# A change to a kernel

A Trainium2 kernel in raw Bass. Each change is traced through the code before it is run; then its result is given, and at the end why.

## The inputs

The reference program's inputs, by name, type and shape:

~~~text
L0_attn_x: float32 [1, 2048, 128]
L0_attn_q_w: float32 [128, 128]
L0_attn_k_w: float32 [128, 128]
L0_attn_v_w: float32 [128, 128]
L0_attn_o_w: float32 [128, 128]
L0_attn_o_b: float32 [128]
L0_attn_unity_scale: float32 []
L0_ffn_W_exp: float32 [128, 512]
L0_ffn_b_exp: float32 [512]
L0_ffn_up_weights: float32 [9, 256, 2, 2]
L0_ffn_up_bias: float32 [512]
L0_ffn_down_weights: float32 [9, 256, 2, 2]
L0_ffn_W_con: float32 [512, 128]
L0_ffn_b_con: float32 [128]
L0_ffn_down_bias: float32 [128]
~~~

## The kernel

This version passes the check below. Parts that the changes do not touch are left out, as marked.

~~~python
from contextlib import ExitStack
import numpy as np
import concourse.bass as bass
from concourse import mybir
F32 = mybir.dt.float32
I32 = mybir.dt.int32
BF16 = mybir.dt.bfloat16
ACT = mybir.ActivationFunctionType
ALU = mybir.AluOpType
AX = mybir.AxisListType
P = 128
S = 2048
NT = S // P
QB = 512
NB = S // QB
TB = QB // P
HID = 512
NC = HID // P
STAGES = 9
NH = 16
D = 8
G = 4
NG = NH // G
STRIDE = 4
LOCAL = 8
KEYS = S // STRIDE
NCH = KEYS // P
PARTS = 3
PROD = PARTS * PARTS * D
# ... lines 30 to 50 stand in the diff
    out_t = out[0].rearrange("(t p) f -> p t f", p=P)
    ctx = ExitStack()
    with ctx:
        def sb(name, shape, dt=F32):
# ... lines 55 to 67 stand in the diff
        UPW = sb("up_folded", [P, HID])
        WT = sb("w_exp_t_sb", [P, NC, P])
        WUP = sb("up_near_sb", [P, UPN])
        WUF = sb("up_far_sb", [P, HID])
        WDN = sb("down_stages_sb", [P, DNN])
        DNW = sb("down_folded", [P, NC, P])
        WCON = sb("w_con_sb", [P, NC, P])
        ARENA = sb("probs_all", [P, 10 * SC])
        BEX = sb("b_exp_sb", [P, NC])
        UBC = sb("up_bias_sb", [P, NC])
        BUP = sb("bias_up", [P, NC])
        ONE = sb("ones", [P, P])
        YB = sb("ffn_bias", [P, 2, P])
        OBB = sb("o_bias", [P, P])
        STAT = sb("stats", [P, NT, 6])
        MV = sb("mean_var", [P, NT, 2])
        VE = sb("var_eps", [P, NT])
# ... lines 85 to 91 stand in the diff
        VW = sb("v_w_sb", [P, P])
        OW = sb("o_w_sb", [P, P])
        UN = sb("unity_sb", [P, 1])
        SG = sb("sigm", [P, 4])
        QK = [ARENA[:, o:o + 2 * QB] for o in (0, 2 * QB)]
# ... lines 97 to 109 stand in the diff
        NM = sb("norms", [64, NB])
        NX = sb("norms_max", [64, 1])
        FLT = sb("bound_row", [1, 64])
        FLP = sb("bound_products", [1, NH + 1])
        FLAG = sb("bounded", [1, 1], mybir.dt.int32)
# ... lines 115 to 125 stand in the diff
        MXL = sb("max_local", [P, NH, TB])
        MX = sb("neg_max", [P, NH, TB])
        MT = sb("neg_max_t", [NH * TB, P])
        MR = sb("neg_max_rest", [NH * TB, P])
        MP = sb("neg_max_parts", [NH * TB, PARTS, P], BF16)
        PS = ctx.enter_context(nc.psum_tensor("ps", [P, 8, 512], F32))
# ... lines 132 to 137 left out
        v_zero = sem("v_zero")
        v_ones = sem("v_ones")
        ld_c = sem("ld_c")
        ld_b = sem("ld_b")
        zero_set = sem("zero_set")
        pads_out = sem("pads_out")
# ... lines 144 to 158 left out
        g_ready = sem("g_ready")
# ... lines 160 to 166 left out
        qkv_ps = sem("qkv_ps")
        qk_ready = sem("qk_ready")
        v_ready = sem("v_ready")
        split = sem("split")
        ks_out = [sem(f"ks_out{b}") for b in range(NB)]
# ... lines 172 to 178 stand in the diff
        sq_done = sem("sq_done")
        nm_ps = sem("nm_ps")
# ... lines 181 to 189 left out
        ld_q = [sem(f"ld_q{g}") for g in range(NG)]
        s_ps = sem("s_ps")
        p_ready = sem("p_ready")
        pv_half = sem("pv_half")
        o_ps = sem("o_ps")
        o_sb = sem("o_sb")
        ot_ps = sem("ot_ps")
        o_den = sem("o_den")
        o_ctx = sem("o_ctx")
        ct_ps = sem("ct_ps")
        ct_sb = sem("ct_sb")
        op_ps = sem("op_ps")
        x2_done = sem("x2_done")
# ... lines 203 to 209 stand in the diff
            out, size = [], n
            while size <= NC * HID:
                out.append(ARENA[:, at:at + size])
                at += size
# ... lines 214 to 219 stand in the diff
        def _(sp):
            sp.dma_start(WUP[:, :], up_near).then_inc(ld_up, 16)
            sp.dma_start(X[:, 0:TB, :], x_t[:, 0:TB, :]).then_inc(ld_x[0], 16)
            sp.dma_start(WDN[:, :], dn_w).then_inc(ld_dn, 16)
            sp.dma_start(X[:, TB:NT, :], x_t[:, TB:NT, :]).then_inc(ld_x[1], 16)
            sp.dma_start(WCON[:, :, :], w_con.rearrange("(c p) d -> p c d", p=P)).then_inc(ld_wc, 16)
            sp.dma_start(QW[:, :], q_w).then_inc(ld_c, 16)
            sp.dma_start(KW[:, :], k_w).then_inc(ld_c, 16)
            sp.dma_start(VW[:, :], v_w).then_inc(ld_c, 16)
# ... lines 229 to 233 left out
            sp.dma_start(MK[:, :], mask_k).then_inc(ld_c, 16)
            sp.dma_start(MQ[:, :, :], mask_q).then_inc(ld_c, 16)
# ... lines 236 to 258 stand in the diff
                    sp.dma_start(KL[i * PARTS * D:(i + 1) * PARTS * D, g, :, :], keys).then_inc(done, 16)
            def load_max(it, g, done):
                sp.dma_start(QS[PROD:ROWS, g, :, :],
                             m_st[:, it, G * g * TB:(G * g + G) * TB, :].rearrange("i (h t) c -> i h (t c)", h=G)
                             ).then_inc(done, 16)
# ... lines 264 to 302 stand in the diff
                    sp.wait_ge(ld_q[g], 16 * SLOT_LOADS)
# ... lines 304 to 310 stand in the diff
                    for g in range(NG):
                        load_q(it, g, ld_mq)
                        load_k(it, g, ld_mq)
# ... lines 314 to 317 left out
                for g in range(NG):
                    load_q(0, g, ld_mq)
                    load_k(0, g, ld_mq)
                    load_max(0, g, ld_mq)
            sp.end_ifs()
# ... lines 323 to 331 stand in the diff
                    load_q(it, g, ld_q[g])
# ... lines 333 to 353 stand in the diff
                    pool.wait_ge(nm_ps, b)
                pool.tensor_tensor(SQ[:, :], QK[b % 2], QK[b % 2], ALU.mult).then_inc(sq_done, 1)
        @block.tensor
        def _(pe):
            def transpose_block(b):
# ... lines 359 to 361 left out
                for t in range(TB):
                    mm = pe.transpose(PS[:, 0, t * P:(t + 1) * P], XN[:, b % 2, t, :], ID[:, :])
                mm.then_inc(xt_ps, 1)
            def ffn_up(b, chunks=range(NC)):
# ... lines 366 to 372 stand in the diff
                    pe.matmul(PS[:, 1 + c, :], UPW[:, c * P:(c + 1) * P], XT[:, :], start=True, stop=True).then_inc(h_ps, 1)
            pe.wait_ge(one_set, 1)
            pe.wait_ge(ld_uf, 16 * NC)
            for r in range(NC):
                mm = pe.matmul(PS[:, (6, 7, 4, 5)[r], :], ONE[32 * r:32 * r + 1, :], WUF[32 * r:32 * r + 1, :], start=True, stop=True)
            mm.then_inc(wbc, 1)
            pe.wait_ge(ld_wt, 16)
            for c in range(NC):
                pe.wait_ge(up_fold, STAGES - 2 + c + 1)
                mm = pe.matmul(PS[:, 1, :], WT[:, c, :], UPB[-1][:, c * HID:(c + 1) * HID], start=(c == 0), stop=(c == NC - 1))
            mm.then_inc(upw_ps, 1)
            pe.wait_ge(ld_un, 16 * 3)
            for j in range(NC):
                for c in range(NC):
                    mm = pe.matmul(PS[:, 7, j:j + 1], UPB[-1][:, c * HID + j * P:c * HID + (j + 1) * P], BEX[:, c:c + 1],
                                   start=(c == 0), stop=(c == NC - 1))
            mm.then_inc(bup_ps, 1)
# ... lines 390 to 395 left out
            for j in range(NC):
                for c in range(NC):
                    mm = pe.matmul(PS[:, 6, j * P:(j + 1) * P], DNB[-1][:, c * HID + j * P:c * HID + (j + 1) * P], WCON[:, c, :],
                                   start=(c == 0), stop=(c == NC - 1))
            mm.then_inc(dnw_ps, 1)
            def ffn_down(b):
                if b == 0:
                    pe.wait_ge(dnw_sb, 1)
                pe.wait_ge(g_ready, NC * (b + 1))
                if b % NB:
                    pe.wait_ge(y_done, b)
                for t in range(TB):
                    for c in range(NC):
                        mm = pe.matmul(PS[:, 5, t * P:(t + 1) * P], GH[:, c, t * P:(t + 1) * P], DNW[:, c, :],
                                       start=(c == 0), stop=(c == NC - 1))
                mm.then_inc(y_ps, 1)
            def turn_rows(b):
                pe.wait_ge(qx_ready, b + 1)
# ... lines 414 to 431 stand in the diff
                if b:
                    pe.wait_ge(nm_step, b)
                for c in range(2):
                    mm = pe.matmul(PS[32 * c:32 * c + 32, 7, :], HS[:, :], SQ[:, QB * c:QB * (c + 1)], start=True, stop=True,
                                   skip_group_check=True)
                mm.then_inc(nm_ps, 1)
# ... lines 438 to 451 left out
                    qkv(b - 1)
            norm_sums(NB - 1)
# ... lines 454 to 466 stand in the diff
                            if n >= 2:
                                pe.wait_ge(mx_red, n - 1)
# ... lines 469 to 471 left out
                            if j < NG:
                                for h in range(G):
                                    mm = pe.matmul(PS[:, half + h, :], QS[0:PROD, j, h, t * P:(t + 1) * P],
                                                   KS[0:PROD, :, G * j + h, :], start=True, stop=True)
                            else:
                                for c in range(2):
                                    pe.matmul(PS[:, half + c, 0:8 * WIN], IDB[:, :],
                                              MQ[:, TB * it + t:TB * it + t + 1, :].to_broadcast([P, 8, WIN]),
                                              start=True, stop=False, skip_group_check=True)
                                    for h in range(8):
                                        hh = 8 * c + h
                                        for w in range(2):
                                            q0 = t * P + w * W
                                            k0 = (2 * t + w) * WSTEP
                                            mm = pe.matmul(PS[w * W:(w + 1) * W, half + c, h * WIN:(h + 1) * WIN],
                                                           QS[0:PROD, hh // G, hh % G, q0:q0 + W],
                                                           KL[0:PROD, hh // G, hh % G, k0:k0 + WIN],
                                                           start=False, stop=(h == 7), skip_group_check=True)
                            mm.then_inc(mx_ps, 1)
                    pe.wait_ge(mx_step, 2 * (it + 1))
# ... lines 492 to 498 stand in the diff
                if it or k >= 3:
                    pe.wait_ge(p_ready, NSTEP * NG * it + k - 2 if k >= 3 else NSTEP * NG * it)
                b0 = 2 * (k % 3)
                if s < 8:
                    pair, h = s // G, s % G
                    for c in range(2):
                        ch = 2 * pair + c
# ... lines 506 to 516 stand in the diff
                if pair == 0 and c == 0:
                    pe.wait_ge(p_ready, NSTEP * n + 4)
                    if n:
# ... lines 520 to 550 stand in the diff
            def project(it):
                pe.wait_ge(ct_sb, it + 1)
                for t in range(TB):
                    mm = pe.matmul(PS[:, 7, t * P:(t + 1) * P], CTT[:, t * P:(t + 1) * P], OW[:, :], start=True, stop=True)
                mm.then_inc(op_ps, 1)
            for it in range(NB):
                for g in range(NG):
                    before = (it, g - 1) if g else (it - 1, NG - 1) if it else None
                    pe.wait_ge(ld_q[g], 16 * SLOT_LOADS * (it + 1))
# ... lines 560 to 570 stand in the diff
                        if s == 6:
                            values(it, g, 0, 0)
                        if before and s == (7 if g else 5):
# ... lines 574 to 582 stand in the diff
            values_local(NB - 1, NG - 1)
            transpose_block(NB)
            turn(NB - 1, NG - 1)
# ... lines 586 to 595 left out
        def _(act):
# ... lines 597 to 602 left out
            act.dma_start(ID[:, :], ident).then_inc(ld_id, 16)
            act.wait_ge(ld_un, 16 * 3)
            act.activation(SG[:, 0:1], UN[:, :], ACT.Exp, scale=-1.0).then_inc(sig, 1)
            def operand(b):
# ... lines 607 to 609 left out
                act.activation(XT[:, :], PS[:, 0, :], ACT.Copy).then_inc(xt_ready, 1)
            def gelu(b):
                for c in range(NC):
# ... lines 613 to 617 left out
                    act.activation(GH[:, c, :], PS[:, 1 + c, :], ACT.Gelu, bias=BUP[:, c:c + 1]).then_inc(g_ready, 1)
            def qkv(b):
                q, sk, lk = QK[b % 2][:, 0:QB], QK[b % 2][:, SOF:LOF], QK[b % 2][:, LOF:2 * QB]
                act.wait_ge(qt_ps, b + 1)
                if b:
# ... lines 623 to 630 stand in the diff
                    act.wait_ge(split, 4 * (b - 1))
                    act.wait_ge(sq_done, b - 1)
                act.activation(q, PS[:, 1, :], ACT.Copy, scale=SG[:, 2:3]).then_inc(qk_ready, 1)
                act.wait_ge(qkv_ps, 3 * b + 2)
# ... lines 635 to 649 stand in the diff
            act.activation(UPW[:, :], PS[:, 1, :], ACT.Copy).then_inc(upw_sb, 1)
            operand(0)
            for b in range(NB + 1):
                if b < NB:
                    gelu(b)
                if b == 0:
                    act.wait_ge(dnw_ps, 1)
                    act.activation(DNW[:, :, :].rearrange("p c d -> p (c d)"), PS[:, 6, :], ACT.Copy).then_inc(dnw_sb, 1)
# ... lines 658 to 664 stand in the diff
            act.activation(SG[:, 3:4], SG[:, 0:1], ACT.Exp).then_inc(sig, 1)
            for b in range(NB):
                act.wait_ge(ks_out[b], 16)
# ... lines 668 to 674 stand in the diff
                    for s in range(NSTEP):
                        k = NSTEP * g + s
                        act.wait_ge(s_ps, NSTEP * u + s + 1)
                        b0 = 2 * (k % 3)
                        if s < 8:
                            pair, h = s // G, s % G
                            if u and h == 0:
                                act.wait_ge(pv_half, 2 * (u - 1) + pair + 1)
                            act.activation(PE_[:, pair, h, :, :], PS[:, b0:b0 + 2, :], ACT.Exp).then_inc(p_ready, 1)
# ... lines 684 to 692 stand in the diff
            for b in range(NB, 2 * NB):
                gelu(b)
# ... lines 695 to 697 left out
        def _(dve):
# ... lines 699 to 712 left out
            def rstd(a, n):
# ... lines 714 to 716 left out
                ln_next(dve.tensor_scalar(y.bitcast(I32), z.bitcast(I32), -1.0, float(0x5F3759DF), ALU.mult, ALU.add))
                for _ in range(3):
                    ln_next(dve.scalar_tensor_tensor(z, y, -0.5, y, ALU.mult, ALU.mult))
                    ln_next(dve.tensor_tensor(z, z, v, ALU.mult))
                    ln_next(dve.scalar_tensor_tensor(y, z, 1.5, y, ALU.add, ALU.mult))
# ... lines 722 to 724 left out
            def normalize(b, xn, done):
                if done is xn_ready:
                    xn = xn[:, b % 2]
                for t in range(TB):
                    i = (b % NB) * TB + t
                    ins = dve.tensor_scalar(xn[:, t, :], X[:, i, :], MV[:, i, 0:1], RS[:, i:i + 1], ALU.subtract, ALU.mult)
                ins.then_inc(done, 1)
            def add_bias(b):
                ts = slice((b % NB) * TB, (b % NB) * TB + TB)
                dve.wait_ge(xn_ready, b + 1)
                bias = YB[:, 0:1, :].to_broadcast([P, TB, P])
                dve.scalar_tensor_tensor(X[:, ts, :], bias, 0.5, X[:, ts, :], ALU.mult, ALU.add).then_inc(r_ready, 1)
# ... lines 737 to 739 left out
            dve.tensor_scalar(SG[:, 1:2], SG[:, 0:1], float(np.sqrt(D)), float(np.sqrt(D)), ALU.mult, ALU.add).then_inc(sig, 1)
            dve.wait_ge(sig, 2)
            dve.reciprocal(SG[:, 2:3], SG[:, 1:2]).then_inc(sig, 1)
            def widen(new, old, w, m, done):
                v = new.rearrange("p (m h s) -> p m h s", m=m, h=2)
                o = old.rearrange("p (m s) -> p m s", m=m)[:, :, None, :].to_broadcast(list(v.shape))
                dve.tensor_tensor(v, o, w, ALU.mult).then_inc(done, 1)
            dve.wait_ge(ld_up, 16)
            at = 2 * NC
# ... lines 749 to 763 left out
            def lengthen(st, w, at, n):
                new, old = DNB[st], DNB[st - 1]
                m = n // 2
                o = old.rearrange("p (c m) -> p c m", c=NC)[:, :, :, None].to_broadcast([P, NC, m, 2])
                dve.tensor_tensor(new.rearrange("p (c m h) -> p c m h", c=NC, h=2), o, w, ALU.mult).then_inc(dn_fold, 1)
# ... lines 769 to 771 left out
            at = 6 * NC
            for st in range(2, STAGES):
                n = 2 ** (st + 1)
                w = WDN[:, at:at + n].rearrange("p (m h) -> p m h", h=2)[:, None, :, :].to_broadcast([P, NC, n // 2, 2])
                lengthen(st, w, at, n)
                at += n
# ... lines 778 to 780 left out
            layernorm(TB, NT - TB)
# ... lines 782 to 788 left out
            def ffn_sum(b):
# ... lines 790 to 792 left out
                ts = slice((b % NB) * TB, (b % NB) * TB + TB)
                dve.scalar_tensor_tensor(X[:, ts, :], PS[:, 5, :].rearrange("p (t d) -> p t d", t=TB), 0.5, X[:, ts, :],
                                         ALU.mult, ALU.add).then_inc(y_done, 1)
            def split_block(b):
                dve.wait_ge(qk_ready, 3 * b + 3)
# ... lines 798 to 804 stand in the diff
                dve.tensor_tensor(QKR, x, p[:, 0, :], ALU.subtract).then_inc(split, 1)
# ... lines 806 to 812 left out
            for b in range(NB):
# ... lines 814 to 818 left out
                normalize(b, XN2, qx_ready)
# ... lines 820 to 833 left out
            dve.tensor_tensor(FLP[:, 0:NH], FLT[:, 0:NH], FLT[:, 32:32 + NH], ALU.mult).then_inc(nm_step, 1)
            dve.wait_ge(nm_step, NB + 3)
            dve.tensor_reduce(FLP[:, NH:NH + 1], FLP[:, 0:NH], AX.X, ALU.max).then_inc(nm_step, 1)
            dve.wait_ge(nm_step, NB + 4)
            dve.tensor_scalar(FLAG[:, :], FLP[:, NH:NH + 1], SAFE * SAFE, None, ALU.is_le).then_inc(flag_set, 1)
            dve.wait_ge(flag_set, 1)
            with dve.If(dve.value_load(FLAG[0:1, 0:1], min_val=0, max_val=1) == 0):
                for it in range(NB):
                    for t in range(TB):
                        for j in range(NG + 1):
# ... lines 844 to 846 left out
                            if j < NG:
                                dve.tensor_reduce(MXS[:, G * j:G * j + G, t], PS[:, half:half + 4, :], AX.X, ALU.max).then_inc(mx_red, 1)
                            else:
                                dve.tensor_reduce(MXL[:, :, t].rearrange("p (c h) -> p c h", c=2),
                                                  PS[:, half:half + 2, 0:8 * WIN].rearrange("p c (h k) -> p c h k", h=8),
# ... lines 852 to 855 left out
                    dve.tensor_scalar(MX[:, :, :], MX[:, :, :], -1.0, None, ALU.mult).then_inc(mx_step, 1)
                    dve.wait_ge(mt_ps, it + 1)
                    dve.tensor_copy(MT[:, :], PS[0:NH * TB, 0, 0:P]).then_inc(mt_step, 1)
# ... lines 859 to 870 left out
            def finish_unit(it, g):
                n = NG * it + g
# ... lines 873 to 888 stand in the diff
                dve.wait_ge(ct_ps, it + 1)
# ... lines 890 to 892 left out
                dve.tensor_tensor(X[:, ts, :], PS[:, 7, :].rearrange("p (t d) -> p t d", t=TB), X[:, ts, :],
# ... lines 894 to 904 stand in the diff
                        finish_unit(it, g - 1)
                    elif it:
                        finish_unit(it - 1, NG - 1)
# ... lines 908 to 918 left out
            finish_unit(NB - 1, NG - 1)
# ... lines 920 to 927 left out
def constants():
    bf = mybir.dt.np(BF16)
    n = np.arange(WIN)
# ... lines 931 to 939 stand in the diff
            key = t * P + w * W + rel
            shut = far | (key < 0)[:, None] | (key >= S)[:, None]
            mq[w * W:(w + 1) * W, t, :] = np.where(shut, BIG, 0.0).T
    ones_l = np.ones((PARTS, NH, LK), np.float32)
    ones_l[:, :, :PADK] = 0.0
# ... lines 945 to 951 stand in the diff
def up_layout(w):
    w = w.reshape(STAGES, HID // 2, 2, 2)
    p, c, h = (np.arange(n).reshape(sh) for n, sh in ((P, (P, 1, 1, 1)), (NC, (1, NC, 1, 1)), (2, (1, 1, 2, 1))))
    near = []
    for st in range(STAGES - 2):
        s = np.arange(2 ** st)
        pair = (c * 2 ** (6 - st) + (p >> (st + 1))) * 2 ** st + s
        near.append(w[st][pair, h, (p >> st) & 1].reshape(P, -1))
    c, s = np.arange(NC)[:, None, None], np.arange(P)
    seven = w[STAGES - 2][(c >> 1) * P + s, h[0], c & 1]
    eight = w[STAGES - 1].transpose(2, 1, 0)
    return np.concatenate(near, 1), np.concatenate([seven.reshape(2, HID), eight.reshape(2, HID)])
def down_layout(w):
    w = w.reshape(STAGES, HID // 2, 2, 2)
    p, c, h = np.arange(P)[:, None, None], np.arange(NC)[:, None], np.arange(2)
    out = [w[STAGES - 1][(c & 1) * P + p, c >> 1, h].reshape(P, -1)]
    c4, h8 = np.arange(NC)[:, None, None], np.arange(2)[:, None]
    out.append(w[STAGES - 2][h8 * P + p[..., None], c4 & 1, h].reshape(P, -1))
    for st in range(STAGES - 3, -1, -1):
        hi = np.arange(2 ** (8 - st))[:, None]
        out.append(w[st][hi * 2 ** st + (p & (2 ** st - 1)), (p >> st) & 1, h].reshape(P, -1))
    return np.concatenate(out, 1)
_INS = ["L0_attn_x", "L0_attn_q_w", "L0_attn_k_w", "L0_attn_v_w", "L0_attn_o_w", "L0_attn_o_b", "L0_attn_unity_scale",
        "L0_ffn_W_exp", "L0_ffn_b_exp", "L0_ffn_up_weights", "L0_ffn_up_far", "L0_ffn_up_bias", "L0_ffn_down_weights", "L0_ffn_W_con",
        "L0_ffn_b_con", "L0_ffn_down_bias"]
def kernel(**inputs):
# ... lines 978 to 981 left out
    laid = {k: np.asarray(v) for k, v in inputs.items()}
# ... lines 983 to 988 stand in the diff
        a = np.ascontiguousarray(laid[name])
        if name in ("L0_attn_q_w", "L0_attn_k_w"):
            a = np.ascontiguousarray(a.reshape(P, NH, D).transpose(0, 2, 1).reshape(P, P))
        arrays[name] = a.reshape(a.shape or (1,))
    arrays.update(constants())
    for name, a in arrays.items():
        args.append(nc.dram_tensor(name, a.shape, mybir.dt.from_np(a.dtype), kind="ExternalInput").ap())
# ... lines 996 to 999 stand in the diff
~~~

## The check

Each version is built for the chip and then run in the instruction-level simulator with its race detector on. The run must end, and the outputs must be finite and agree with the reference within bounds. A version can fail by a data race, a semaphore race, a deadlock, NaN or inf, wrong values, a read of memory that it has not written, or a refusal by the build. The simulator fills memory that was never written with NaN and refuses most reads of bytes that still belong to an earlier tile.

## Change 1, to the kernel above

~~~diff
--- before.py
+++ after.py
@@ -30,21 +30,24 @@
 ROWS = PROD + PARTS
 UPN = NC * (2 ** STAGES // NC * 2 - 2)
 DNN = 24 + 2 ** STAGES * 2 - 8
-SLOT_LOADS = 2 * PARTS + 3
+SLOT_LOADS = PARTS + 3
 W = 64
 WIN = 3 * (W + 2 * LOCAL) // 4
 WSTEP = 3 * W // 4
 PADK = 3 * LOCAL // 4
 LK = 3 * S // 4 + 32
 TK = 3 * P // 4
-TWIN = TK + 2 * PADK
 BW = (TB - 1) * TK + P
 VC = 32
+V1 = D + 1
+VSW = 3 * V1
+VLW = 2 * V1
+XLW = 3 * S // 4 + 16
 BIG = -1.0e30
 EPS = 1e-5
 SAFE = 40.0
 SC = 2 * QB
-NSTEP = 10
+NSTEP = 9
 def program(nc, x, q_w, k_w, v_w, o_w, o_b, unity, w_exp_t, b_exp, up_near, up_far, up_b, dn_w, w_con, b_con, dn_b,
             ident, identb, mask_k, mask_q, head_sel, ones_s, ones_l, zeros_q, out):
     x_t = x[0].rearrange("(t p) f -> p t f", p=P)
@@ -55,13 +58,11 @@
             return ctx.enter_context(nc.sbuf_tensor(name, shape, dt))
         def sem(name):
             return ctx.enter_context(nc.semaphore(name))
-        q_st = nc.dram_tensor("q_parts", [NB, PARTS, P, QB], BF16, kind="Internal").ap()
+        q_st = nc.dram_tensor("q_parts", [NB, PARTS, PARTS, P, QB], BF16, kind="Internal").ap()
         ks_st = nc.dram_tensor("k_strided_parts", [NCH, PARTS, P, P], BF16, kind="Internal").ap()
         kl_st = nc.dram_tensor("k_local_parts", [PARTS, P, LK], BF16, kind="Internal").ap()
         m_st = nc.dram_tensor("neg_max_by_query", [PARTS, NB, NH * TB, P], BF16, kind="Internal").ap()
-        v_st = nc.dram_tensor("v_local_by_key", [LK, NH * VC], F32, kind="Internal").ap()
         X = sb("resid", [P, NT, P])
-        N_MASKS = 2
         XN = sb("xnorm", [P, 2, TB, P])
         XT = sb("xnorm_t", [P, QB])
         GH = sb("gelu_h", [P, NC, QB])
@@ -85,7 +86,7 @@
         RS = sb("rstd", [P, NT])
         ID = sb("ident_sb", [P, P])
         IDB = sb("identb_sb", [P, P], BF16)
-        MK = sb("mask_k_sb", [P, P])
+        MK = sb("mask_k_sb", [P, TB + 2, W])
         MQ = sb("mask_q_sb", [P, NT, WIN], BF16)
         QW = sb("q_w_sb", [P, P])
         KW = sb("k_w_sb", [P, P])
@@ -97,13 +98,13 @@
         QKR = ARENA[:, 4 * QB:6 * QB]
         QKP = [ARENA[:, o:o + 3 * QB].bitcast(BF16).rearrange("p (i s) -> p i s", i=PARTS) for o in (6 * QB, 9 * QB)]
         SOF, LOF = QB, QB + P
-        VN = sb("v_block", [P, 2, 3, NH, VC])
-        VS = sb("v_strided", [P, NCH, NH, VC])
-        ZR = sb("zeros", [LK - PADK - 3 * S // 4, NH * VC])
+        VS = sb("v_strided", [P, NCH, NH * VSW + VC - VLW])
+        VL = sb("v_local", [P, NT, NH * VLW + VC - VLW])
         ZB = sb("zerosb", [P, LK - PADK - 3 * S // 4], BF16)
         XN2 = sb("xnorm2", [P, TB, P])
         XT2 = sb("xnorm2_t", [P, QB])
-        XTR = sb("xnorm2_t_by_key", [P, QB])
+        XTS = sb("xnorm2_t_strided", [P, NB, P])
+        XTL = sb("xnorm2_t_local", [P, XLW])
         RSN = sb("rstd_tmp", [P, NT])
         SQ = sb("squares", [P, 2 * QB], BF16)
         HS = sb("head_sel_sb", [P, 32], BF16)
@@ -115,11 +116,10 @@
         KS = sb("k_strided", [ROWS, NCH, NH, P], BF16)
         QS = sb("q_slots", [ROWS, NG, G, QB], BF16)
         KL = sb("k_local", [ROWS, NG, G, BW], BF16)
-        VL = sb("v_local", [P, NG, TB, G, VC])
         PE_ = ARENA[:, 0:8 * SC].rearrange("p (a h c q) -> p a h c q", a=2, h=G, c=2)
-        PL = ARENA[:, 8 * SC:10 * SC].rearrange("p (h t q) -> p h t q", h=G, t=TB)
-        OS = sb("o_sb", [P, QB])
-        RD = sb("rden", [P, TB, G])
+        PL = ARENA[:, 8 * SC:9 * SC].rearrange("p (h t q) -> p h t q", h=G, t=TB)
+        OS = sb("o_sb", [P, QB // 2])
+        RD = sb("rden", [P, 2, G, 2])
         CT = sb("ctx_rows", [P, TB, P])
         CTT = sb("ctx_t", [P, QB])
         MXS = sb("max_strided", [P, NH, TB])
@@ -172,7 +172,6 @@
         kl_out = [sem(f"kl_out{b}") for b in range(NB)]
         q_out = [sem(f"q_out{b}") for b in range(NB)]
         pl_ready = sem("pl_ready")
-        v_out = [sem(f"v_out{b}") for b in range(NB)]
         sig = sem("sig")
         ld_ks = [sem(f"ld_ks{b}") for b in range(NB)]
         ld_mq = sem("ld_mq")
@@ -203,7 +202,7 @@
         one_set = sem("one_set")
         qtr_part = sem("qtr_part")
         qtr_ready = sem("qtr_ready")
-        vl_zero = sem("vl_zero")
+        xtl_zero = sem("xtl_zero")
         bup_set = sem("bup_set")
         obias_added = sem("obias_added")
         def levels(n, at):
@@ -214,6 +213,8 @@
                 size *= 2
             return out
         UPB = [WUP[:, 0:2 * NC]] + levels(4 * NC, 0)
+        def pairs_of(b):
+            return range(max(0, TB * b - 1), TB * b + TB - (b < NB - 1))
         DNB = [WDN[:, 0:2 * NC]] + levels(4 * NC, 2 * NC * HID)
         block = ctx.enter_context(nc.Block())
         @block.sync
@@ -236,23 +237,19 @@
             sp.dma_start(HS[:, :], head_sel).then_inc(ld_c, 16)
             sp.dma_start(m_st, zeros_q).then_inc(pads_out, 16)
             sp.dma_start(KS[PROD:ROWS, :, :, :], ones_s).then_inc(pads_out, 16)
-            sp.wait_ge(zero_set, N_MASKS)
+            sp.wait_ge(zero_set, 1)
             for a, n in ((0, PADK), (PADK + 3 * S // 4, LK - PADK - 3 * S // 4)):
                 sp.dma_start(kl_st[:, :, a:a + n].rearrange("j p k -> p j k"),
                              ZB[:, None, 0:n].to_broadcast([P, PARTS, n])).then_inc(pads_out, 16)
-                sp.dma_start(v_st[a:a + n, :], ZR[0:n, :]).then_inc(pads_out, 16)
-            sp.wait_ge(pads_out, 16 * 6)
+            sp.wait_ge(pads_out, 16 * 4)
             def load_strided(b):
                 sp.wait_ge(ks_out[b], 16)
-                src = bass.AP(ks_st.tensor, ks_st.offset + b * PARTS * P * P,
-                              [[0, PARTS], [NH * P, PARTS * D], [1, NH * P]])
-                sp.dma_start(KS[0:PROD, b, :, :].rearrange("r h k -> r (h k)"), src).then_inc(ld_ks[b], 16)
+                for i in range(PARTS):
+                    sp.dma_start(KS[i * PARTS * D:(i + 1) * PARTS * D, b, :, :].rearrange("r h k -> r (h k)"),
+                                 ks_st[b].rearrange("j (d h) k -> (j d) (h k)", h=NH)).then_inc(ld_ks[b], 16)
             def load_q(it, g, done):
-                for i in range(PARTS):
-                    src = bass.AP(q_st.tensor, q_st.offset + (it * PARTS + i) * P * QB + G * g * QB,
-                                  [[0, PARTS], [NH * QB, D], [1, G * QB]])
-                    rows = slice(i * PARTS * D, (i + 1) * PARTS * D)
-                    sp.dma_start(QS[rows, g, :, :].rearrange("r h s -> r (h s)"), src).then_inc(done, 16)
+                src = q_st[it].rearrange("i j (d h) s -> (i j d) h s", h=NH)[:, G * g:G * (g + 1), :]
+                sp.dma_start(QS[0:PROD, g, :, :], src).then_inc(done, 16)
             def load_k(it, g, done):
                 keys = kl_st.rearrange("j (d h) s -> (j d) h s", h=NH)[:, G * g:G * (g + 1), it * 3 * P:it * 3 * P + BW]
                 for i in range(PARTS):
@@ -264,39 +261,32 @@
             def load_ones(it, g):
                 hs = slice(G * g, G * g + G)
                 sp.dma_start(KL[PROD:ROWS, g, :, :], ones_l[:, hs, it * 3 * P:it * 3 * P + BW]).then_inc(ld_q[g], 16)
-            def load_v(it, g):
-                src = bass.AP(v_st.tensor, v_st.offset + it * 3 * P * NH * VC + G * g * VC,
-                              [[NH * VC, TWIN], [TK * NH * VC, TB], [1, G * VC]])
-                sp.dma_start(VL[0:TWIN, g, :, :, :].rearrange("p t h c -> p t (h c)"), src).then_inc(ld_q[g], 16)
             for b in range(NB):
                 sp.wait_ge(split, 4 * b + 4)
                 sp.dma_start(ks_st[b].rearrange("j p k -> p j k"), QKP[b % 2][:, :, SOF:LOF]).then_inc(ks_out[b], 16)
                 sp.dma_start(kl_st[:, :, PADK + 3 * P * b:PADK + 3 * P * (b + 1)].rearrange("j p k -> p j k"),
                              QKP[b % 2][:, :, LOF:2 * QB]).then_inc(kl_out[b], 16)
-                sp.dma_start(q_st[b].rearrange("i p s -> p i s"), QKP[b % 2][:, :, 0:QB]).then_inc(q_out[b], 16)
+                for j in range(PARTS):
+                    sp.dma_start(q_st[b, :, j].rearrange("i p s -> p i s"), QKP[b % 2][:, :, 0:QB]).then_inc(q_out[b], 16)
                 if b == 0:
                     for g in range(NG):
                         load_max(0, g, ld_q[g])
                         load_ones(0, g)
                 if b == 1:
                     load_strided(0)
-                    sp.wait_ge(q_out[0], 16)
+                    sp.wait_ge(q_out[0], 16 * PARTS)
                     for g in range(NG):
                         load_q(0, g, ld_q[g])
                 if b == 2:
                     load_strided(1)
                     for c in range(2):
                         sp.wait_ge(kl_out[c], 16)
-                        sp.wait_ge(v_out[c], 16)
-                    sp.wait_ge(vl_zero, 1)
                     for g in range(NG // 2):
                         load_k(0, g, ld_q[g])
-                        load_v(0, g)
             load_strided(2)
             load_strided(3)
             for g in range(NG // 2, NG):
                 load_k(0, g, ld_q[g])
-                load_v(0, g)
             sp.wait_ge(flag_set, 1)
             with sp.If(sp.value_load(FLAG[0:1, 0:1], min_val=0, max_val=1) == 0):
                 for g in range(NG):
@@ -304,7 +294,7 @@
                 for b in range(NB):
                     sp.wait_ge(kl_out[b], 16)
                 for b in range(NB):
-                    sp.wait_ge(q_out[b], 16)
+                    sp.wait_ge(q_out[b], 16 * PARTS)
                 for it in range(NB):
                     if it:
                         sp.wait_ge(mx_ps, 5 * TB * it)
@@ -323,9 +313,7 @@
             for b in range(NB):
                 sp.wait_ge(kl_out[b], 16)
             for b in range(NB):
-                sp.wait_ge(q_out[b], 16)
-            for b in range(NB):
-                sp.wait_ge(v_out[b], 16)
+                sp.wait_ge(q_out[b], 16 * PARTS)
             for it in range(1, NB):
                 for g in range(NG):
                     sp.wait_ge(o_ps, NG * (it - 1) + g + 1)
@@ -333,21 +321,23 @@
                     load_k(it, g, ld_q[g])
                     load_max(it, g, ld_q[g])
                     load_ones(it, g)
-                    load_v(it, g)
             for b in range(NB):
                 sp.wait_ge(y_done, NB + b + 1)
                 sp.dma_start(out_t[:, b * TB:(b + 1) * TB, :], X[:, b * TB:(b + 1) * TB, :]).then_inc(x_out, 16)
             sp.wait_ge(x_out, 16 * NB)
         @block.gpsimd
         def _(pool):
-            pool.memset(ZR[:, :], 0.0).then_inc(zero_set, 1)
             pool.memset(ZB[:, :], 0.0).then_inc(zero_set, 1)
-            pool.memset(VL[:, :, :, :, :].rearrange("p g w h c -> p (g w h c)"), 0.0).then_inc(vl_zero, 1)
-            pool.memset(VN[:, :, :, :, :], 0.0).then_inc(v_zero, 1)
-            pool.memset(VS[:, :, :, :], 0.0).then_inc(v_zero, 1)
+            pool.memset(XTL[:, 0:PADK], 0.0).then_inc(xtl_zero, 1)
+            pool.memset(XTL[:, PADK + 3 * S // 4:XLW], 0.0).then_inc(xtl_zero, 1)
+            pool.memset(VS[:, :, :], 0.0).then_inc(v_zero, 1)
+            pool.memset(VL[:, :, :], 0.0).then_inc(v_zero, 1)
             pool.wait_ge(v_zero, 2)
-            pool.memset(VN[:, :, :, :, D:D + 1], 1.0).then_inc(v_ones, 1)
-            pool.memset(VS[:, :, :, D:D + 1], 1.0).then_inc(v_ones, 1)
+            pool.memset(VS[:, :, 0:NH * VSW].rearrange("p c (h k) -> p c h k", h=NH)[:, :, :, V1 + D:V1 + D + 1], 1.0).then_inc(v_ones, 1)
+            for r in range(2):
+                pool.wait_ge(v_ones, r + 1)
+                pool.memset(VL[r * W:(r + 1) * W, :, 0:NH * VLW].rearrange("p t (h k) -> p t h k", h=NH)[:, :, :, r * V1 + D:r * V1 + D + 1],
+                            1.0).then_inc(v_ones, 1)
             for b in range(NB):
                 pool.wait_ge(qk_ready, 3 * b + 3)
                 if b:
@@ -366,7 +356,7 @@
                 pe.wait_ge(xt_ready, b + 1)
                 if 2 <= b < NB:
                     pe.wait_ge(qk_ready, 3 * (b - 1))
-                    pe.wait_ge(v_ready, 2 * (b - 1))
+                    pe.wait_ge(v_ready, 3 * (b - 1))
                 for c in chunks:
                     if b % NB:
                         pe.wait_ge(g_ready, NC * (b - 1) + c + 1)
@@ -414,18 +404,26 @@
                 if b:
                     pe.wait_ge(qtr_ready, b)
                 for t in range(TB):
-                    mm = pe.transpose(PS[:, 6, t * P:(t + 1) * P], XN2[:, t, :], ID[:, :])
+                    natural = PS[:, 6, :].rearrange("p (a t r q) -> p a r t q", a=2, t=2, r=2)[:, t // 2, t % 2]
+                    mm = pe.transpose(natural, XN2[:, t, :], ID[:, :])
                 mm.then_inc(qt_ps, 1)
             def qkv(b):
                 pe.wait_ge(qt_ready, b + 1)
                 if b:
                     pe.wait_ge(qk_ready, 3 * b)
-                    pe.wait_ge(v_ready, 2 * b)
+                    pe.wait_ge(v_ready, 3 * b)
                 pe.matmul(PS[:, 1, :], QW[:, :], XT2[:, :], start=True, stop=True).then_inc(qkv_ps, 1)
+                pe.wait_ge(qtr_part, b + 1)
+                pe.matmul(PS[:, 2, 0:P], KW[:, :], XTS[:, b, :], start=True, stop=True)
                 pe.wait_ge(qtr_ready, b + 1)
-                pe.matmul(PS[:, 2, :], KW[:, :], XTR[:, :], start=True, stop=True).then_inc(qkv_ps, 1)
-                for t in range(TB):
-                    mm = pe.matmul(PS[:, 3, t * P:(t + 1) * P], XTR[:, t * P:(t + 1) * P], VW[:, :], start=True, stop=True)
+                pe.matmul(PS[:, 2, P:QB], KW[:, :], XTL[:, PADK + 3 * P * b:PADK + 3 * P * (b + 1)], start=True, stop=True).then_inc(qkv_ps, 1)
+                pe.wait_ge(xtl_zero, 2)
+                pe.wait_ge(g_ready, NC * min(b + 2, NB))
+                mm = pe.matmul(PS[:, 3, 0:P], XTS[:, b, :], VW[:, :], start=True, stop=True)
+                for n, t in enumerate(pairs_of(b), 1):
+                    for r in range(2):
+                        mm = pe.matmul(PS[r * W:(r + 1) * W, 3 + n // TB, n % TB * P:(n % TB + 1) * P],
+                                       XTL[:, (2 * t + r) * WSTEP:(2 * t + r) * WSTEP + W], VW[:, :], start=True, stop=True)
                 mm.then_inc(qkv_ps, 1)
             def norm_sums(b):
                 pe.wait_ge(sq_done, b + 1)
@@ -454,13 +452,13 @@
             pe.wait_ge(nm_step, NB + 1)
             pe.transpose(PS[0:1, 7, 0:64], NX[:, :], ID[0:64, 0:64]).then_inc(bt_ps, 1)
             pe.wait_ge(qk_ready, 3 * NB)
-            pe.wait_ge(v_ready, 2 * NB)
+            pe.wait_ge(v_ready, 3 * NB)
             pe.wait_ge(flag_set, 1)
             with pe.If(pe.value_load(FLAG[0:1, 0:1], min_val=0, max_val=1) == 0):
                 for b in range(NB):
-                    pe.wait_ge(ld_ks[b], 16)
+                    pe.wait_ge(ld_ks[b], 16 * PARTS)
                 for it in range(NB):
-                    pe.wait_ge(ld_mq, 16 * 2 * PARTS * NG * (it + 1))
+                    pe.wait_ge(ld_mq, 16 * (PARTS + 1) * NG * (it + 1))
                     for t in range(TB):
                         for j in range(NG + 1):
                             n = 5 * TB * it + 5 * t + j
@@ -492,7 +490,7 @@
                     pe.transpose(PS[0:NH * TB, 0, 0:P], MX[:, :, :].rearrange("p h t -> p (h t)"), ID[:, :]).then_inc(mt_ps, 1)
                 pe.wait_ge(mt_step, 5 * NB)
                 pe.wait_ge(mx_red, 5 * TB * NB)
-                pe.wait_ge(ld_mq, 16 * (2 * PARTS * NG * NB + (2 * PARTS + 1) * NG))
+                pe.wait_ge(ld_mq, 16 * ((PARTS + 1) * NG * NB + (PARTS + 2) * NG))
             pe.end_ifs()
             def scores(it, g, s):
                 k = NSTEP * g + s
@@ -506,11 +504,12 @@
                         mm = pe.matmul(PS[:, b0 + c, :], KS[:, ch, G * g + h, :], QS[:, g, h, :],
                                        start=True, stop=True)
                 else:
-                    for c in range(2):
-                        h = 2 * (s - 8) + c
+                    for h in range(G):
                         for t in range(TB):
-                            mm = pe.matmul(PS[:, b0 + c, t * P:(t + 1) * P], KL[:, g, h, t * TK:t * TK + P],
-                                           QS[:, g, h, t * P:(t + 1) * P], start=True, stop=True)
+                            for r in range(2):
+                                w = 2 * t + r
+                                mm = pe.matmul(PS[r * W:(r + 1) * W, b0 + h // 2, (h % 2 * TB + t) * W:(h % 2 * TB + t + 1) * W],
+                                               KL[:, g, h, w * WSTEP:w * WSTEP + W], QS[:, g, h, w * W:(w + 1) * W], start=True, stop=True)
                 mm.then_inc(s_ps, 1)
             def values(it, g, pair, c):
                 n = NG * it + g
@@ -520,31 +519,35 @@
                         pe.wait_ge(o_sb, n)
                 if pair == 1 and c == 0:
                     pe.wait_ge(p_ready, NSTEP * n + 8)
-                for h in range(G):
-                    mm = pe.matmul(PS[VC * h:VC * (h + 1), 6, :], VS[:, 2 * pair + c, G * g + h, :], PE_[:, pair, h, c, :],
-                                   start=(pair == 0 and c == 0), stop=False, skip_group_check=True)
+                for r in range(2):
+                    for h in range(G):
+                        at = VSW * (G * g + h) + V1 * (1 - r)
+                        probs = PE_[:, pair, h, c, :].rearrange("p (t r q) -> p r t q", t=TB, r=2)[:, r]
+                        mm = pe.matmul(PS[VC * h:VC * (h + 1), 6, 0:QB // 2], VS[:, 2 * pair + c, at:at + VC], probs,
+                                       start=(pair == 0 and c == 0 and r == 0), stop=False, skip_group_check=True)
                 if c == 1:
                     mm.then_inc(pv_half, 1)
             def values_local(it, g):
                 n = NG * it + g
-                pe.wait_ge(pl_ready, 2 * n + 2)
+                pe.wait_ge(pl_ready, n + 1)
                 for t in range(TB):
                     for h in range(G):
-                        mm = pe.matmul(PS[VC * h:VC * (h + 1), 6, t * P:(t + 1) * P], VL[:, g, t, h, :],
+                        at = VLW * (G * g + h)
+                        mm = pe.matmul(PS[VC * h:VC * (h + 1), 6, t * W:(t + 1) * W], VL[:, TB * it + t, at:at + VC],
                                        PL[:, h, t, :], start=False, stop=True, skip_group_check=True)
                 mm.then_inc(o_ps, 1)
             def turn(it, g):
                 n = NG * it + g
                 pe.wait_ge(o_sb, n + 1)
                 if n:
-                    pe.wait_ge(o_ctx, n)
+                    pe.wait_ge(o_ctx, 2 * n)
                 if g == 0 and it:
                     pe.wait_ge(x2_done, it)
-                for t in range(TB):
+                for t in range(2):
                     mm = pe.transpose(PS[:, 7, t * P:(t + 1) * P], OS[:, t * P:(t + 1) * P], ID[:, :])
                 mm.then_inc(ot_ps, 1)
             def ctx_turn(it):
-                pe.wait_ge(o_ctx, NG * (it + 1))
+                pe.wait_ge(o_ctx, 2 * NG * (it + 1))
                 for t in range(TB):
                     mm = pe.transpose(PS[:, 7, t * P:(t + 1) * P], CT[:, t, :], ID[:, :])
                 mm.then_inc(ct_ps, 1)
@@ -560,11 +563,10 @@
                     for s in range(NSTEP):
                         if it == 0 and g == 0 and s in (0, G):
                             for c in range(2):
-                                pe.wait_ge(ld_ks[2 * (s // G) + c], 16)
+                                pe.wait_ge(ld_ks[2 * (s // G) + c], 16 * PARTS)
                         scores(it, g, s)
-                        if before and s == 1:
+                        if before and s == 2:
                             values(*before, 1, 0)
-                        if before and s == 2:
                             values(*before, 1, 1)
                         if before and s == 4:
                             values_local(*before)
@@ -574,9 +576,9 @@
                             turn(*before)
                         if s == 7 and it and g == 0:
                             ctx_turn(it - 1)
-                        if s == 8:
+                        if s == 7:
                             values(it, g, 0, 1)
-                        if s == 9 and it and g == 0:
+                        if s == 8 and it and g == 0:
                             project(it - 1)
             values(NB - 1, NG - 1, 1, 0)
             values(NB - 1, NG - 1, 1, 1)
@@ -623,8 +625,8 @@
                     act.wait_ge(qkv_ps, 3 * b)
                 act.activation(XT2[:, :], PS[:, 6, :], ACT.Copy).then_inc(qt_ready, 1)
                 xs = PS[:, 6, :].rearrange("p (a r) -> p a r", r=STRIDE)
-                act.activation(XTR[:, 0:P], xs[:, :, 0], ACT.Copy).then_inc(qtr_part, 1)
-                act.activation(XTR[:, P:QB].rearrange("p (a r) -> p a r", r=STRIDE - 1), xs[:, :, 1:STRIDE],
+                act.activation(XTS[:, b, :], xs[:, :, 0], ACT.Copy).then_inc(qtr_part, 1)
+                act.activation(XTL[:, PADK + 3 * P * b:PADK + 3 * P * (b + 1)].rearrange("p (a r) -> p a r", r=STRIDE - 1), xs[:, :, 1:STRIDE],
                                ACT.Copy).then_inc(qtr_ready, 1)
                 act.wait_ge(qkv_ps, 3 * b + 1)
                 if b >= 2:
@@ -635,15 +637,14 @@
                 act.activation(sk, PS[:, 2, 0:P], ACT.Copy).then_inc(qk_ready, 1)
                 act.activation(lk, PS[:, 2, P:QB], ACT.Copy).then_inc(qk_ready, 1)
                 act.wait_ge(qkv_ps, 3 * b + 3)
-                if b >= 2:
-                    act.wait_ge(v_out[b - 2], 16)
-                act.activation(VN[:, b % 2, :, :, 0:D], PS[:, 3, P:QB].rearrange("p (t h d) -> p t h d", t=3, d=D),
-                               ACT.Copy).then_inc(v_ready, 1)
-                act.activation(VS[:, b, :, 0:D], PS[:, 3, 0:P].rearrange("p (h d) -> p h d", d=D),
-                               ACT.Copy).then_inc(v_ready, 1)
-                act.wait_ge(v_ready, 2 * b + 1)
-                act.dma_start(v_st[PADK + 3 * P * b:PADK + 3 * P * (b + 1), :].rearrange("(t p) c -> p t c", p=P),
-                              VN[:, b % 2].rearrange("p t h c -> p t (h c)")).then_inc(v_out[b], 16)
+                vps = PS[:, 3:5, :].rearrange("p a b -> p (a b)")
+                n = len(pairs_of(b))
+                act.activation(VS[:, b, 0:NH * VSW].rearrange("p (h k) -> p h k", h=NH)[:, :, V1:V1 + D],
+                               vps[:, 0:P].rearrange("p (h d) -> p h d", d=D), ACT.Copy).then_inc(v_ready, 1)
+                for r in range(2):
+                    rows, ts = slice(r * W, (r + 1) * W), slice(pairs_of(b)[0], pairs_of(b)[0] + n)
+                    act.activation(VL[rows, ts, 0:NH * VLW].rearrange("p t (h k) -> p t h k", h=NH)[:, :, :, r * V1:r * V1 + D],
+                                   vps[rows, P:(n + 1) * P].rearrange("p (t h d) -> p t h d", t=n, d=D), ACT.Copy).then_inc(v_ready, 1)
             act.wait_ge(sig, 3)
             act.activation(SG[:, 3:4], SG[:, 0:1], ACT.Gelu).then_inc(sig, 1)
             act.wait_ge(upw_ps, 1)
@@ -658,7 +659,7 @@
                 if b < NB - 1:
                     operand(b + 1)
                 if b == 1:
-                    act.wait_ge(v_ones, 2)
+                    act.wait_ge(v_ones, 3)
                 if b >= 1:
                     qkv(b - 1)
             act.wait_ge(sig, 4)
@@ -668,7 +669,7 @@
             for b in range(NB):
                 act.wait_ge(kl_out[b], 16)
             for b in range(NB):
-                act.wait_ge(q_out[b], 16)
+                act.wait_ge(q_out[b], 16 * PARTS)
             for it in range(NB):
                 for g in range(NG):
                     u = NG * it + g
@@ -684,9 +685,8 @@
                         else:
                             if u:
                                 act.wait_ge(o_ps, u)
-                            h = 2 * (s - 8)
-                            act.activation(PL[:, h:h + 2, :, :].rearrange("p h t q -> p h (t q)"),
-                                           PS[:, b0:b0 + 2, :], ACT.Exp).then_inc(p_ready, 1)
+                            act.activation(PL[:, :, :, :].rearrange("p h t q -> p (h t q)"),
+                                           PS[:, b0:b0 + 2, :].rearrange("p a b -> p (a b)"), ACT.Exp).then_inc(p_ready, 1)
             act.wait_ge(sig, 5)
             act.activation(SG[:, 3:4], SG[:, 0:1], ACT.Gelu).then_inc(sig, 1)
             operand(NB)
@@ -798,7 +798,7 @@
                 if b >= 2:
                     dve.wait_ge(ks_out[b - 2], 16)
                     dve.wait_ge(kl_out[b - 2], 16)
-                    dve.wait_ge(q_out[b - 2], 16)
+                    dve.wait_ge(q_out[b - 2], 16 * PARTS)
                 x, p = QK[b % 2], QKP[b % 2]
                 dve.tensor_copy(p[:, 0, :], x).then_inc(split, 1)
                 dve.wait_ge(split, 4 * b + 1)
@@ -873,16 +873,17 @@
                 dve.wait_ge(o_ps, n + 1)
                 if n:
                     dve.wait_ge(ot_ps, n)
-                dve.tensor_copy(OS[:, :], PS[:, 6, :]).then_inc(o_sb, 1)
+                dve.tensor_copy(OS[:, :], PS[:, 6, 0:QB // 2]).then_inc(o_sb, 1)
                 dve.wait_ge(ot_ps, n + 1)
-                ov = PS[:, 7, :].rearrange("p (t h c) -> p t h c", t=TB, h=G)
-                dve.reciprocal(RD[:, :, :], ov[:, :, :, D]).then_inc(o_den, 1)
+                ov = PS[:, 7, 0:QB // 2].rearrange("p (t h c) -> p t h c", t=2, h=G)
+                dve.reciprocal(RD[:, :, :, :], ov[:, :, :, D:D + V1 + 1:V1]).then_inc(o_den, 1)
                 dve.wait_ge(o_den, n + 1)
                 if g == 0 and it:
                     dve.wait_ge(ct_ps, it)
-                dve.tensor_tensor(CT[:, :, G * D * g:G * D * (g + 1)].rearrange("p t (h d) -> p t h d", h=G),
-                                  ov[:, :, :, 0:D], RD[:, :, :, None].to_broadcast([P, TB, G, D]),
-                                  ALU.mult).then_inc(o_ctx, 1)
+                for r in range(2):
+                    dve.tensor_tensor(CT[:, r:TB:2, G * D * g:G * D * (g + 1)].rearrange("p t (h d) -> p t h d", h=G),
+                                      ov[:, :, :, r * V1:r * V1 + D], RD[:, :, :, r:r + 1].to_broadcast([P, 2, G, D]),
+                                      ALU.mult).then_inc(o_ctx, 1)
             def finish_block(it):
                 ts = slice(it * TB, it * TB + TB)
                 dve.tensor_tensor(X[:, ts, :], X[:, ts, :], OBB[:, None, :].to_broadcast([P, TB, P]), ALU.add).then_inc(obias_added, 1)
@@ -894,11 +895,11 @@
                                   ALU.add).then_inc(x2_done, 1)
             def mask_local(it, g):
                 n = NG * it + g
-                for c in range(2):
-                    dve.wait_ge(p_ready, NSTEP * n + 9 + c)
-                    pl = PL[:, 2 * c:2 * c + 2, :, :].rearrange("p h t q -> p (h t) q")
-                    dve.scalar_tensor_tensor(pl, pl, 3.0e38, MK[:, None, :].to_broadcast([P, 2 * TB, P]), ALU.min,
-                                             ALU.mult).then_inc(pl_ready, 1)
+                dve.wait_ge(p_ready, NSTEP * n + 9)
+                edge = 0 if it == 0 else 2 if it == NB - 1 else 1
+                band = MK[:, edge:edge + TB, :].rearrange("p t q -> p (t q)")[:, None, :].to_broadcast([P, G, TB * W])
+                pl = PL[:, :, :, :].rearrange("p h t q -> p h (t q)")
+                dve.scalar_tensor_tensor(pl, pl, 3.0e38, band, ALU.min, ALU.mult).then_inc(pl_ready, 1)
             for it in range(NB):
                 for g in range(NG):
                     if g:
@@ -931,9 +932,12 @@
     rel = STRIDE * (n // 3) + n % 3 + 1 - LOCAL
     q = np.arange(W)
     far = np.abs(rel[:, None] - q[None, :]) > LOCAL
-    keys = np.arange(P)
-    relt = STRIDE * (keys // 3) + keys % 3 + 1 - LOCAL
-    mask_k = np.where(np.abs(relt[:, None] - keys[None, :]) <= LOCAL, 1.0, 0.0)
+    inside = np.abs(np.concatenate([rel, np.full(W - WIN, BIG)])[:, None] - q[None, :]) <= LOCAL
+    mask_k = np.zeros((2, W, TB + 2, W), np.float32)
+    for t in range(TB + 2):
+        for w in range(2):
+            key = (0 if t == 0 else NT - 1 if t == TB + 1 else 1) * P + w * W + np.concatenate([rel, np.zeros(W - WIN)])
+            mask_k[w, :, t, :] = inside & ((key >= 0) & (key < S))[:, None]
     mq = np.zeros((P, NT, WIN), np.float32)
     for t in range(NT):
         for w in range(2):
@@ -945,7 +949,7 @@
     ones_l[:, :, PADK + 3 * S // 4:] = 0.0
     return {
         "ident": np.eye(P, dtype=np.float32), "identb": np.eye(P).astype(bf),
-        "mask_k": mask_k.astype(np.float32), "mask_q": mq.astype(bf), "head_sel": np.tile(np.eye(NH, 32), (D, 1)).astype(bf),
+        "mask_k": mask_k.reshape(P, TB + 2, W), "mask_q": mq.astype(bf), "head_sel": np.tile(np.eye(NH, 32), (D, 1)).astype(bf),
         "ones_s": np.ones((PARTS, NCH, NH, P)).astype(bf), "ones_l": ones_l.astype(bf),
         "zeros_q": np.zeros((PARTS, NB, NH * TB, P)).astype(bf),
     }
@@ -983,6 +987,7 @@
     laid["L0_ffn_up_weights"], laid["L0_ffn_up_far"] = up_layout(laid["L0_ffn_up_weights"])
     laid["L0_ffn_down_weights"] = down_layout(laid["L0_ffn_down_weights"])
     laid["L0_ffn_W_exp"] = laid["L0_ffn_W_exp"].T
+    laid["L0_attn_x"] = laid["L0_attn_x"].reshape(2 * NB, 2, 2, W, P).transpose(0, 2, 1, 3, 4).reshape(1, S, P)
     for name in ("L0_ffn_b_exp", "L0_ffn_up_bias"):
         laid[name] = laid[name].reshape(NC, P).T
     for name in _INS:
@@ -996,4 +1001,4 @@
     args.append(nc.dram_tensor("out", (1, S, P), F32, kind="ExternalOutput").ap())
     program(nc, *args)
     r = run(nc, [arrays], core_ids=[0])
-    return r.results[0]["out"]
+    return r.results[0]["out"].reshape(2 * NB, 2, 2, W, P).transpose(0, 2, 1, 3, 4).reshape(1, S, P)
~~~

### Trace

**Step 1. Hunks in order.**
- Constants: SLOT_LOADS 9→6, NSTEP 10→9; new V1=9, VSW=27, VLW=18, XLW=1552; TWIN removed.
- `q_st` gains a j axis; `v_st` goes.
- MK becomes [P,6,64]. VN, ZR, XTR and the old VL go; new VS [P,4,446], VL [P,16,302], XTS, XTL. PL and OS halve, RD is reshaped.
- Semaphores: `v_out` and `vl_zero` go, `xtl_zero` comes; `pairs_of` is new.
- SP: merged `load_q`, split `load_strided`, three `q_out` stores, no `load_v`.
- Pool: new memsets.
- PE: `v_ready` in threes, natural-order transpose, V windows in banks 3 and 4, half-size local scores, doubled `values`, two-tile `turn`, moved steps.
- ACT: XTS/XTL, VS/VL copies, one local Exp.
- DVE: half-width OS, per-r CT, one mask op. Host: new mask, rows of x and out permuted.

**Step 2. Space.** In bytes, removed: VN 12288, VS 8192, ZR 2048, VL 8192, XTR 2048, MK 512, OS 2048, sum 35328. Added: VS 7136, VL 19328, XTS 2048, XTL 6208, MK 1536, OS 1024, sum 37280. Growth is 1952. The printed buffers total about 182 KiB, under the roughly 208 KiB the Trainium skill's SBUF page leaves usable.

**Step 3. Load counts.** Per slot: `load_q` 1, `load_k` 3, `load_max` 1, `load_ones` 1, which is 6 = SLOT_LOADS. `ld_mq` gets 4 per g, matching `(PARTS + 1) * NG * (it + 1)`; the tail adds 5 per g, matching PARTS+2. `pads_out`: zeros, ones and two pads, 4. `zero_set` is 1 from ZB. `ld_ks` and every printed `q_out` wait are 16·3.

**Step 4. Does merged `load_q` address correctly?** Strides: d is 16·512 with count 8, so j is 65536 = 128·512 and i is three times that; `(i j d)` is one axis of 72 rows. Row i·24+j·8+d holds query part i, as three stores put `QKP[:, i]` at every j. Keys at that row hold part j. The product pairs each i with each j.

**Step 5. Row permutation.** Tile 2a+r, partition 64t+q, holds natural row 256a+128t+64r+q. The transpose writes `natural[:, t // 2, t % 2]` of "p a r t q", i.e. columns 256a+128t+64r+q. So XT2, XTS and XTL are in natural order, and the max path keeps its indexing. The output is a [P,2,64] view in bank 6 holding 128 fp32 words per transpose; fp32 words each land at their own address. Whether the builder accepts a 3-D output for a 2-D input is not printed; the total matches, and a 3-D moving operand against a 2-D output already stands in the max branch.

**Step 6. V windows.** `pairs_of` gives 0..2, 3..6, 7..10, 11..15. Block 0's last window ends at 5·48+64 = 304, below the written 390. Block 1's ends at 13·48+64 = 688, below 774. Block 3's ends at 31·48+64 = 1552 = XLW. Pads 0:6 and 1542:1552 are zeroed by Pool, and PE waits `xtl_zero` 2 before the V matmuls. Slots reach 5 in block 3: bank 3+5//4 = 4, columns 128:256. ACT reads `vps[rows, P:(n + 1) * P]`, at most column 768, exactly what was written.

**Step 7. Is bank 4 free?** It is also `ffn_up` chunk 3. qkv(1) waits `g_ready` 12, so gelu(0..2) has read it; `ffn_up(3)` waits `v_ready` 6, so qkv(1)'s V was copied first. qkv(3) waits 16, and PE waits `v_ready` 12 before scores. Can the wait on `g_ready` hang? PE already waited `qt_ready` b+1, which ACT issues after gelu(b+1), so those increments come without further PE work.

**Step 8. VS and VL contents.** Head stride 27 in VS: zeros 0..8, V 9..16, one at 17, zeros 18..26. r=0 starts at 27h+9 and yields V in rows 0..8, zeros in 9..17; r=1 starts at 27h and swaps them. The largest end is 414+32 = 446, the buffer width. In VL, partitions 0..63 fill columns 0..8 and 64..127 fill 9..17; the end is 270+32 = 302. Rows 18..31 carry neighbouring finite data that no later slice uses. Pool chains the ones with `v_ones` 1, 2, 3; ACT waits 3 before qkv(0). All bytes are memset before that.

**Step 9. Local scores and mask.** Window w = 2t+r reads KL columns 48w..48w+64, at most 400 of 416. Output column (h%2·4+t)·64 in bank b0+h//2 flattens to (h t q), the PL layout. Window rows 60..63 are real or padded keys; could their Exp give inf times zero? `ALU.min` with 3.0e38 precedes the multiply, so the product is 0. MK edge 0 uses entries 0..3, middle 1..4, last 2..5; entry 0 is tile 0 and entry 5 tile 15. `MK[:, :]` on three dims is partial indexing, as `VN[:, b % 2]` was; shapes agree as [128,6,64].

**Step 10. PSUM accumulation, bank 6.** `start` holds only at pair 0, c 0, r 0, once per head quadrant over columns 0:256. The PSUM page's rule is that a first matmul clears the `has_written` bits of its bank by quadrant, not the data; each head has its own, so heads do not disturb each other. All 256 columns are written before OS is copied.

**Step 11. Schedule.** scores k uses banks 2(k%3) and for k >= 3 waits `p_ready` 36it+k−2, freeing step k−3; for k < 3 it waits 36it in later blocks. k runs 0..35, so the next block restarts with bank pair 0 in rotation. `values(before,1,·)` at s=2 needs `p_ready` 9n+8 of the previous unit, whose scores are issued. ACT at s=4 needs `pv_half` 2(u−1)+2, issued at s=2; at s=8 it needs `o_ps` u, issued at s=4. For g=0: turn at s=5, `ctx_turn` at s=7 on `o_ctx` 8·it, project at s=8. The DVE call order between is partly left out, but no PE step before project needs DVE's mask of the new unit. The last `values_local` waits `pl_ready`, which follows all Exps, so `transpose_block(NB)` may write bank 0.

**Step 12. Finish.** OS column 64t+q = 128a+64(t%2)+q turns to partition 64(t%2)+q, tile a. `D:D+V1+1:V1` picks 8 and 17. `CT[:, r:TB:2]` places tile 2a+r, the permuted order of X. RD is waited through `o_den`. `o_ctx` rises by 2 per unit, and turn waits 2n. The host transpose swaps two axes of size 2 and is its own inverse.

**Step 13. Weighing.** No printed line fails. The riskiest new access is V's use of bank 4, closed by `pe.wait_ge(g_ready, NC * min(b + 2, NB))` together with `pe.wait_ge(v_ready, 3 * (b - 1))`. Residual doubt lies in the builder's view of the 3-D transpose output and in left-out lines. The forecast is a pass.

Verdict before the run: it passes the check (chance of passing: 85 in 100).

### Result

The version passed the check. It also gave the right result on a Trainium2 chip.

## Why change 1 passed

A near version was refused by the build:

~~~text
AssertionError: matmul: the stationary operand (lhsT) lowers to [[1552, 128], [48, 2], [1, 64]], which must be a [K, M] pattern with exactly one free dimension (got 3 dims including the partition dim); slice or rearrange lhsT so its free dims merge (the compiler back end: "RHS AP can only have one free dimension")
  line 1001, in kernel: program(nc, *args)
  line 348, in program: @block.tensor
  line 450, in _: qkv(b - 1)
  line 426, in qkv: mm = pe.matmul(PS[:, 3 + n // TB, n % TB * P:(n % TB + 1) * P], window_pair(t), VW[:, :], start=True, stop=True)
~~~

From that version to this one (the hunks that bear on the fault; 5 others are left out):

~~~diff
--- before.py
+++ after.py
@@ -541,5 +541,5 @@
                 pe.wait_ge(o_sb, n + 1)
                 if n:
-                    pe.wait_ge(o_ctx, n)
+                    pe.wait_ge(o_ctx, 2 * n)
                 if g == 0 and it:
                     pe.wait_ge(x2_done, it)
~~~

The place most easily broken is the V projection over overlapping key windows. Two windows of one pair start `WSTEP` = 48 columns apart but are `W` = 64 wide, so together they are not one even run of 128 columns.

The near version passed both at once as `window_pair(t)`. The message prints its pattern, `[[1552, 128], [48, 2], [1, 64]]`: partitions, then two free dimensions that cannot merge, because 48 is not 64. The builder refused it. The rule comes from the message: lhsT must have "exactly one free dimension".

Here the loop `for r in range(2)` takes `XTL[:, (2 * t + r) * WSTEP:(2 * t + r) * WSTEP + W]`, one step-1 run of 64, and places its rows with `PS[r * W:(r + 1) * W, ...]`. Each half starts at PSUM partition 0 or 64.

The results spill into bank 4, which `ffn_up` also uses. `pe.wait_ge(g_ready, NC * min(b + 2, NB))` holds the V matmuls until the gelu reads are done, and `pe.wait_ge(v_ready, 3 * (b - 1))` holds the next `ffn_up` until V is copied out. What happens without either wait is not run.

The trace in hindsight. The forecast was right. Steps 6 and 7 decided it: windows end at 304, 688 and 1552, V fills at most 768 columns, and bank 4 is guarded; all recount. Step 7 is false in "which ACT issues after gelu(b+1)" for b = 3: `qkv(3)` follows gelu(3), whose `g_ready` is 16; the wait is 16 through `min`, so its conclusion stands. No step asked whether the new stationary operands have one free dimension, the rule that stopped the near version; `XTL`, `VS` and `VL` slices each do. Step 5 rested on a guess about the three-dimensional transpose output; the run settles that the builder accepts it and the values are right. Step 11 partly rested on left-out DVE lines.

To carry over. When a change feeds overlapping windows to a matmul as the stationary operand, write out its access pattern and check that the free dimensions merge into one; if not, one cure is to give each window its own matmul, as here. When the extra output spills into another PSUM bank, find the waits in both directions against that bank's other user.
